# A change to a kernel

A Trainium2 kernel in raw Bass. Each change is traced through the code before it is run; then its result is given, and at the end why.

## The inputs

From the reference program:

~~~python
kernel_name = 'mk_gnn_resnorm_d4_gnn_r8_44db38'
~~~

The reference program's inputs, by name, type and shape:

~~~text
x: float32 [6250, 128]
src: int32 [100000]
dst: int32 [100000]
edge_attr_128: float32 [100000, 128]
edge_type_3: int32 [100000]
edge_weight: float32 [100000]
L0_gnn_u: float32 [64, 128]
L0_gnn_W0: float32 [128, 384]
L0_gnn_b0: float32 [128]
L0_gnn_W1: float32 [128, 128]
L0_gnn_b1: float32 [128]
L0_gnn_W2: float32 [128, 128]
L0_gnn_b2: float32 [128]
L0_gnn_g0: float32 [128]
L0_gnn_bt0: float32 [128]
L0_gnn_g1: float32 [128]
L0_gnn_bt1: float32 [128]
L0_gnn_g2: float32 [128]
L0_gnn_bt2: float32 [128]
L1_gnn_W: float32 [128, 128]
L1_gnn_b: float32 [128]
L2_gnn_Wmsg: float32 [3, 256, 128]
L2_gnn_bmsg: float32 [3, 128]
L2_gnn_Wupd: float32 [256, 128]
L2_gnn_bupd: float32 [128]
L2_gnn_gamma: float32 [128]
L2_gnn_beta: float32 [128]
L3_gnn_W: float32 [128, 128]
L3_gnn_b: float32 [128]
L3_gnn_gamma: float32 [128]
L3_gnn_beta: float32 [128]
~~~

## The kernel

This version passes the check below. Parts that the changes do not touch are left out, as marked.

~~~python
from contextlib import ExitStack
import concourse.bass as bass
from concourse import mybir
ALU = mybir.AluOpType
ACT = mybir.ActivationFunctionType
AX_X = mybir.AxisListType.X
F32 = mybir.dt.float32
BF16 = mybir.dt.bfloat16
I32 = mybir.dt.int32
U32 = mybir.dt.uint32
U8 = mybir.dt.uint8
DVE = mybir.EngineType.DVE
P = 128
N = 6250
E = 100000
D = 128
TYPES = 3
GROUPS = -(-N // P)
LAST = N - (GROUPS - 1) * P
STEP = 7
STEPS = GROUPS // STEP
SHIFT = 7
NO_NODE = 63 * P
BATCH = 10
SRING = 3
# ... lines 26 to 28 left out
COLS = MAIN + TAIL
ROUNDS = MAIN // (BATCH * SRING)
assert P * MAIN + TAIL_LANES * TAIL == E and ROUNDS * BATCH * SRING == MAIN
CH = 8
RING = 4
CHUNKS = 832
BATCHES = CHUNKS // CH
RROUNDS = BATCHES // RING
assert (E + GROUPS * (P - 1)) // P <= CHUNKS and RROUNDS * RING * CH == CHUNKS
ROW = D + 2
ONE, LANE1 = D, D + 1
PAY = 8
P_SRC, P_SRCT, P_LANE1, P_ONE, P_TYPE, P_W = 0, 1, 2, 3, 4, 7
# ... lines 42 to 48 stand in the diff
BN_COLS = 250
NBN = N // BN_COLS
def first_of(i):
    return isinstance(i, int) and i == 0
class Chain:
    def __init__(self, eng, sem):
        self.eng, self.sem, self.n, self.at = eng, sem, 0, None
    def mark(self, ins):
        self.n += 1
        ins.then_inc(self.sem, 1)
        return self.n if self.at is None else self.at + (self.n - self.start)
    def wait(self, value):
        self.eng.wait_ge(self.sem, value)
    def link(self, ins):
        self.wait(self.mark(ins))
    def enter(self, i, per):
        self.start, self.per, self.at = self.n, per, i * per + self.n
    def leave(self, turns):
        assert self.n - self.start == self.per, (self.n - self.start, self.per)
        self.n = self.start + self.per * turns
        self.at = None
def gnn_kernel(nc, x, src, dst, edge_attr, edge_type, edge_weight, u, W0, b0, W1, b1, W2, b2,
               g0, bt0, g1, bt1, g2, bt2, L1W, L1b, Wmsg, bmsg, Wupd, bupd, gam2, bet2,
               W3, b3, gam3, bet3, out):
    with ExitStack() as ctx:
        def sb(name, shape, dt=F32):
            return ctx.enter_context(nc.sbuf_tensor(name, shape, dt))
        def sem(name):
            return ctx.enter_context(nc.semaphore(name))
        def dram(name, shape, dt=F32):
            return nc.dram_tensor(name, shape, dt).ap()
        slots_src = dram("slots_src", [P, CHUNKS, ROW])
        slots_dst = dram("slots_dst", [P, CHUNKS, PAY])
# ... lines 82 to 86 left out
        X = sb("X", [P, GROUPS, D])
        A = sb("A", [P, GROUPS * D])
# ... lines 89 to 91 left out
        rows_raw = sb("rows_raw", [P, RING * CH * AW])
        zr = sb("zr", [P, STEP, D])
        zt = sb("zt", [P, STEP, D])
# ... lines 95 to 99 left out
        at_src = sb("at_src", [1, CHUNKS], I32)
        at_dst = sb("at_dst", [1, CHUNKS], I32)
        masks = masks_raw[:, :].bitcast(U8)[:, 0:GROUPS * COLS].rearrange("p (b c) -> p b c", c=COLS)
        sums_flat = masks_raw[:, 0:GROUPS * AW]
        sums = sums_flat.rearrange("p (g w) -> p g w", w=AW)
        onehot = masks_raw[:, GROUPS * AW:GROUPS * AW + 2 * CH * P].rearrange(
# ... lines 106 to 113 left out
        group_b = lists_raw[:, 8 * COLS:8 * COLS + COLS // 2].bitcast(BF16)
        slot_src, slot_dst = listed(9), listed(10)
        B = lists_raw[:, 0:GROUPS * D]
        At = A[:, :].rearrange("p (g d) -> p g d", d=D)
# ... lines 118 to 124 stand in the diff
        msgs = rows_raw[:, 0:STEP * TYPES * D].rearrange("p (j f) -> p j f", j=STEP)
        lane_ids = sb("lane_ids", [P, P])
        group_ids = sb("group_ids", [P, GROUPS])
        chunk_ids = sb("chunk_ids", [BATCHES, CH])
        ident = sb("ident", [P, P])
        before = sb("before", [P, P])
        ones = sb("ones", [P, P])
        eps_col = sb("eps_col", [P, 1])
        cnt = sb("cnt", [P, GROUPS])
        small = sb("small", [P, 6, GROUPS])
# ... lines 135 to 142 left out
        rstd = sb("rstd", [P, GROUPS])
        nmr = sb("nmr", [P, GROUPS])
        rcnt = sb("rcnt", [P, GROUPS])
        ctype = sb("ctype", [P, TYPES, GROUPS])
        dinv = sb("dinv", [P, GROUPS])
        deg = sb("deg", [P, 3, GROUPS])
        wraw = zt[:, 0:6, :]
        wT = sb("wT", [P, 6, D])
# ... lines 151 to 159 stand in the diff
        bn_c = sb("bn_c", [P, 3, 4])
        rowv = sb("rowv", [P, 5, D])
        ps = ctx.enter_context(nc.psum_tensor("ps", [P, 8, 512], F32))
        def bank(b, n=512):
            return ps[:, b, 0:n]
        keys_in, lists_in, x_in, w_in, tail_in = (sem(s) for s in (
            "keys_in", "lists_in", "x_in", "w_in", "tail_in"))
        zero_ready, zero_done, consts, gp_ones = (sem(s) for s in (
            "zero_ready", "zero_done", "consts", "gp_ones"))
        chain_sem = sem("vector_chain")
        pad_ready, masks_made, counted, counts_summed = (sem(s) for s in (
            "pad_ready", "masks_made", "counted", "counts_summed"))
        cols_ready, at_out, at_in = sem("cols_ready"), sem("at_out"), sem("at_in")
        slots_ready, pay_ready = sem("slots_ready"), sem("pay_ready")
        prep_in, prep_t, prep_out, bc_done, bc_copied, bias0_done, bias0_out = (sem(s) for s in (
            "prep_in", "prep_t", "prep_out", "bc_done", "bc_copied", "bias0_done", "bias0_out"))
        edge_rows_in = [sem(f"edge_rows_in{r}") for r in range(SRING)]
        staged_a, staged_b, staged_tail = sem("staged_a"), sem("staged_b"), sem("staged_tail")
        issued = sem("issued")
        scattered_a = [sem(f"scattered_a{r}") for r in range(SRING)]
        scattered_b = [sem(f"scattered_b{r}") for r in range(SRING)]
# ... lines 181 to 187 stand in the diff
        st = {s: {k: sem(f"{s}_{k}") for k in "ztcmr"} for s in
              ("mlp0", "mlp1", "mlp2", "x1", "f1", "g2", "h2", "f2", "g3", "f3")}
        bn_in = sem("bn_in")
        mv_done, sd_done = sem("mv_done"), sem("sd_done")
# ... lines 192 to 203 stand in the diff
        def tslot(j, base=0):
            return ps[:, base + j // 4, (j % 4) * D:(j % 4 + 1) * D]
# ... lines 206 to 210 left out
        def product(s, j, width):
            return ps[:, 4 * s + j // 2, (j % 2) * AW:(j % 2) * AW + width]
# ... lines 213 to 220 left out
        def row(v):
            return v.rearrange("(a d) -> a d", a=1)
# ... lines 223 to 226 left out
        def _(sp):
# ... lines 228 to 233 left out
            full, last = by_group(x)
# ... lines 235 to 237 left out
            for k, w in ((3, W1), (4, W2), (5, L1W)):
                sp.dma_start(wraw[:, k, :], w).then_inc(w_in, 16)
            for t in range(TYPES):
                for h in range(2):
                    sp.dma_start(wcat[:, TYPES * h + t, :], Wmsg[t, h * D:(h + 1) * D, :]).then_inc(w_in, 16)
            sp.dma_start(wcat[:, 6:8, :], Wupd.rearrange("(h i) o -> i h o", h=2)).then_inc(w_in, 16)
            sp.dma_start(w3[:, :], W3).then_inc(w_in, 16)
# ... lines 245 to 265 stand in the diff
                sp.dma_start(edge_rows[:, r, :, 0:D], attr_main[:, bass.ds(at, BATCH), :]).then_inc(
                    edge_rows_in[r], 16)
# ... lines 268 to 282 left out
            with sp.Fori(0, RROUNDS) as i:
                for r in range(RING):
                    sp.wait_ge(products, i * RING + (r + 1))
                    sp.dma_start(slot_rows[:, r, :, :],
                                 slots_src[:, bass.ds(i * (RING * CH) + r * CH, CH), :]).then_inc(
                        slot_rows_in[r], 16)
# ... lines 289 to 295 stand in the diff
                sp.wait_ge(st["g2"]["r"], i * STEP + (STEP + NEAR))
                sp.dma_start(msg_table[:, bass.ds(i * STEP, STEP), :], msgs).then_inc(msg_out, 16)
            with sp.Fori(0, STEPS) as i:
                sp.wait_ge(st["g3"]["r"], i + 1)
                sp.dma_start(z_table[:, bass.ds(i * STEP, STEP), :],
                             At[:, bass.ds(i * STEP, STEP), :]).then_inc(z_out, 16)
            sp.wait_ge(y_ready, GROUPS)
            full, last = by_group(out)
            sp.dma_start(full, X[:, 0:GROUPS - 1, :]).then_inc(y_out, 16)
            sp.dma_start(last, X[0:LAST, GROUPS - 1, :]).then_inc(y_out, 16)
            sp.wait_ge(y_out, 32)
# ... lines 307 to 312 stand in the diff
                      allow_small_or_imprecise_dtypes=True).then_inc(consts, 1)
            pool.iota(chunk_ids[:, :], [[1, CH]], base=0, channel_multiplier=CH,
                      allow_small_or_imprecise_dtypes=True).then_inc(consts, 1)
            pool.memset(ones[:, :], 1.0).then_inc(consts, 1)
            pool.memset(eps_col[:, :], EPS).then_inc(consts, 1)
            pool.wait_ge(consts, 5)
            pool.affine_select(out=ident[:, :], in_=ones[:, :], pattern=[[-1, P]], base=0,
# ... lines 320 to 329 stand in the diff
                    pool.sem_inc(issued, 1)
                    pool.wait_ge(edge_rows_in[r], i * 16 + 16)
                    pool.sem_inc(issued, 1)
# ... lines 333 to 341 left out
            def scatter_payloads(i, r):
                at = i * (SRING * BATCH) + r * BATCH
# ... lines 344 to 377 left out
            pool.wait_ge(st["f1"]["z"], GROUPS)
            pool.memset(sums_flat, 0.0).then_inc(sums_zero2, 1)
            pool.wait_ge(msg_out, 16 * STEPS)
            gather(msg_table.rearrange("p g (t d) -> (p g t) d", t=TYPES), 2)
            pool.wait_ge(st["f2"]["z"], GROUPS)
# ... lines 383 to 405 stand in the diff
                for j in range(STEP):
                    g = i * STEP + j
                    act.copy(zr[:, j, :], X[:, bass.ds(g, 1), :].rearrange("p a d -> p (a d)")).then_inc(
                        prep_in, 1)
                    act.wait_ge(xt_done, g + 1)
                    act.copy(A[:, bass.ds(g * D, D)], bank(6, D)).then_inc(xt_copied, 1)
            def stage_a(i, r):
                at = i * (SRING * BATCH) + r * BATCH
# ... lines 414 to 431 left out
            def copy_t(stage, i):
                act.wait_ge(st[stage]["t"], i + 1)
                act.copy(zt_flat, tslots()).then_inc(st[stage]["c"], 1)
# ... lines 435 to 453 left out
            def affine_cols(i):
                for j in range(STEP):
                    act.activation(zr[:, j, :], A[:, bass.ds((i * STEP + j) * D, D)], ACT.Identity,
                                   bias=bn_c[:, 2, 3:4], scale=bn_c[:, 2, 2:3]).then_inc(st["x1"]["z"], 1)
# ... lines 458 to 462 left out
            def ln_sqrt(k):
                act.wait_ge(mv_done, k)
                act.activation(sd[:, :], mv[:, 1, :], ACT.Sqrt,
                               bias=eps_col[:, :]).then_inc(sd_done, 1)
            def stage_gather(layer, i, r):
# ... lines 468 to 472 left out
                if layer == 1:
                    act.copy(node_rows[:, r, :, D:AW],
                             ordered[:, bass.ds(b * CH, CH), P_ONE:PAY]).then_inc(extras_ready, 1)
            def stage_rest(layer):
# ... lines 477 to 497 stand in the diff
            def copy_upd(i):
                for j in range(STEP):
                    act.wait_ge(st["h2"]["m"], i * STEP + (j + 1))
                    act.copy(Bt[:, bass.ds(i * STEP + j, 1), :].rearrange("p a d -> p (a d)"),
                             ps[:, WIDE_BANKS[j], TYPES * D:]).then_inc(upd_copied, 1)
            with act.Fori(0, STEPS - 1) as i:
                copy_upd(i)
                copy_t("h2", i + 1)
            copy_upd(STEPS - 1)
# ... lines 507 to 525 stand in the diff
                               B[:, bass.ds(i * (STEP * D), STEP * D)], ACT.Square).then_inc(sq_ready, 1)
            act.wait_ge(rowsd_in, 1)
            act.activation(rowv[:, 2, :], rowv[:, 1, :], ACT.Sqrt, bias=eps_col[:, :]).then_inc(rowsd_out, 1)
            ln_sqrt(5)
        @block.tensor
        def _(pe):
            def count_sums(k):
                pe.matmul(ps[:, 7, 0:GROUPS], before[:, :], cnt[:, :], start=True, stop=True)
                pe.matmul(ps[:, 7, 2 * GROUPS:3 * GROUPS], ones[:, :], cnt[:, :], start=True,
# ... lines 535 to 541 stand in the diff
                if k:
# ... lines 543 to 560 stand in the diff
                rows = slot_rows if q == 0 else node_rows
                with pe.Fori(0, RROUNDS) as i:
                    for r in range(RING):
                        b = i * RING + r
                        pe.wait_ge(onehot_ready, b + (q * BATCHES + 1))
                        pe.wait_ge(added, b * CH + (CH + q * CHUNKS))
                        if q == 1:
                            pe.wait_ge(extras_ready, b + 1)
                        if q == 0:
                            pe.wait_ge(slot_rows_in[r], i * 16 + 16)
                        else:
                            pe.wait_ge(gathered[r], i * (16 * CH) + ((q - 1) * RROUNDS + 1) * (16 * CH))
                        for j in range(CH):
                            ins = pe.matmul(product(r % 2, j, width), onehot[:, r % 2, j, :],
                                            rows[:, r, j, 0:width], start=True, stop=True)
                        ins.then_inc(products, 1)
            def turn(stage, i):
                for j in range(STEP):
                    pe.wait_ge(st[stage]["z"], i * STEP + (j + 1))
                    ins = pe.transpose(tslot(j), zr[:, j, :], ident[:, :])
                ins.then_inc(st[stage]["t"], 1)
# ... lines 582 to 612 left out
            def dense(stage, w, bias, i):
                pe.wait_ge(st[stage]["c"], i + 1)
                for j in range(STEP):
                    ins = pe.matmul(tslot(j, 2), zt[:, j, :], w, start=True, stop=bias is None)
                    if bias is not None:
                        ins = pe.matmul(tslot(j, 2), ones[0:1, :], bias, start=False, stop=True)
# ... lines 619 to 655 stand in the diff
                    pe.matmul(bank(b), ones[:, :], v[:, k * per:(k + 1) * per], start=(k == 0), stop=False,
                              skip_group_check=True)
                return pe.matmul(bank(b, D), ones[0:LAST, :], v[0:LAST, (GROUPS - 1) * D:GROUPS * D],
# ... lines 659 to 664 left out
        def _(dve):
            chain = Chain(dve, chain_sem)
            mark, link, wait = chain.mark, chain.link, chain.wait
            def tile(v, g):
                return v[:, bass.ds(g, 1), :].rearrange("p a d -> p (a d)")
# ... lines 670 to 679 left out
            def start_slots(k):
# ... lines 681 to 687 left out
                link(dve.scalar_tensor_tensor(out=small[:, 4, :], in0=small[:, 3, :], scalar=float(P),
                                              in1=ps[:, 7, 0:GROUPS], op0=ALU.mult, op1=ALU.add))
                link(dve.tensor_scalar(start_at[:, :], small[:, 4, :], -1.0, None, ALU.add))
                link(dve.tensor_tensor(below[:, :, :],
# ... lines 692 to 697 stand in the diff
                link(dve.memset(pos, 0.0))
                scans = []
                for g in range(GROUPS + 1):
# ... lines 701 to 705 left out
                    if g:
                        running, scanned = scans[g - 1]
                        wait(last if g > 1 else scanned)
                        last = mark(dve.copy_predicated(pos, masks[:, g - 1, :], running))
                wait(last)
                link(dve.tensor_copy(tmp_i, pos))
                link(dve.tensor_scalar(tmp2_i, tmp_i, P - 1, None, ALU.bitwise_and))
# ... lines 713 to 723 stand in the diff
            link(dve.scalar_tensor_tensor(out=pay[:, :, P_SRC], in0=tmp2_i, scalar=float(GROUPS), in1=tmp_i,
                                          op0=ALU.mult, op1=ALU.add))
            dve.wait_ge(counts_summed, 1)
            start_slots(0)
            link(rank(slot_src))
            dve.sem_inc(slots_ready, 1)
# ... lines 730 to 740 stand in the diff
            dve.scalar_tensor_tensor(out=pay[:, :, P_SRCT], in0=pay[:, :, P_SRC], scalar=float(TYPES),
                                     in1=type_i, op0=ALU.mult, op1=ALU.add)
            dve.memset(pay[:, :, P_ONE], 1.0)
# ... lines 744 to 794 stand in the diff
            def group_stats(v, i):
                for j in range(STEP):
                    g = i * STEP + j
                    dve.bn_stats(tile(stats, g), tile(v, g)).then_inc(stats_done, 1)
# ... lines 799 to 815 left out
            def normalised(to, v, g):
                return dve.tensor_scalar(to, tile(v, g), rstd[:, bass.ds(g, 1)], nmr[:, bass.ds(g, 1)],
                                         ALU.mult, ALU.add)
# ... lines 819 to 835 left out
            for k, stage in enumerate(("mlp0", "mlp1", "mlp2")):
# ... lines 837 to 847 left out
                ins = dve.tensor_tensor(c[:, 3:4], cols[:, 5 + 2 * k:6 + 2 * k], c[:, 1:2], ALU.subtract)
# ... lines 849 to 854 left out
            with dve.Fori(0, STEPS) as i:
                dve.wait_ge(st["x1"]["t"], i + 1)
                dve.tensor_tensor(step_of(X, i), step_of(X, i), grouped(tslots()), ALU.add).then_inc(
                    st["x1"]["r"], 1)
                dve.wait_ge(st["x1"]["r"], i + 1)
                group_stats(X, i)
            layer_norm_scale()
            with dve.Fori(0, STEPS) as i:
                for j in range(STEP):
# ... lines 864 to 869 stand in the diff
            mark(dve.tensor_scalar(sd[:, :], sums[:, :, D], 1.0, None, ALU.max))
            link(dve.tensor_scalar(deg[:, 0, :], sums[:, :, AW - 1], 1.0, None, ALU.add))
            mark(dve.tensor_scalar(deg[:, 1, :], deg[:, 0, :], 1e-30, None, ALU.max))
            link(dve.reciprocal(rcnt[:, :], sd[:, :]))
            dve.sem_inc(deg_ready, 1)
# ... lines 875 to 897 left out
            def normalised_operands(stage):
                def operands(i):
                    if not first_of(i):
                        dve.wait_ge(st[stage]["t"], i)
# ... lines 902 to 918 stand in the diff
            operands(1)
            g2_results(0)
            with dve.Fori(1, STEPS - 1) as i:
# ... lines 922 to 925 left out
            dve.sem_inc(st["h2"]["r"], NEAR)
# ... lines 927 to 931 left out
                    dve.tensor_copy(zr[:, j, :], tile(X, g)).then_inc(st["h2"]["z"], 1)
            def h2_results(i):
                for js in (range(0, 3), range(3, 6), range(6, 7)):
                    marks = {}
                    for t in range(TYPES):
                        for j in js:
# ... lines 938 to 943 left out
                            else:
                                wait(marks[j])
                                ins = dve.scalar_tensor_tensor(out=tile(At, g), in0=part, scalar=share,
# ... lines 947 to 949 left out
                                else:
                                    ins.then_inc(st["h2"]["r"], 1)
            h2_operands(0)
            with dve.Fori(0, STEPS - 1) as i:
                chain.enter(i, 2 * STEP)
                h2_operands(i + 1)
                h2_results(i)
# ... lines 957 to 962 stand in the diff
                if not first_of(i):
                    dve.wait_ge(st["f2"]["t"], i)
                for j in range(STEP):
                    g = i * STEP + j
                    dve.scalar_tensor_tensor(out=zr[:, j, :], in0=tile(sums, g)[:, 0:D],
                                             scalar=rcnt[:, bass.ds(g, 1)], in1=tile(At, g),
                                             op0=ALU.mult, op1=ALU.add).then_inc(st["f2"]["z"], 1)
            def f2_results(i):
                dve.wait_ge(st["f2"]["m"], i + 1)
                dve.tensor_tensor(step_of(Bt, i), grouped(tslots(2)), step_of(Bt, i), ALU.add).then_inc(
                    st["f2"]["r"], 1)
                dve.wait_ge(st["f2"]["r"], i + 1)
# ... lines 975 to 987 stand in the diff
                dve.wait_ge(gelu_done, i + 1)
                link(dve.scalar_tensor_tensor(out=step_of(X, i), in0=step_of(X, i), scalar=2.0,
                                              in1=step_of(Bt, i), op0=ALU.mult, op1=ALU.add))
# ... lines 991 to 1025 stand in the diff
            dve.wait_ge(sum_h, 1)
            over_banks(0, rowv[:, 0, :])
            with dve.Fori(0, STEPS) as i:
                dve.tensor_tensor(step_of(Bt, i), step_of(Bt, i), rowv[:, 0:1, :].broadcast_to([P, STEP, D]),
# ... lines 1030 to 1068 left out
~~~

## The check

Each version is built for the chip and then run in the instruction-level simulator with its race detector on. The run must end, and the outputs must be finite and agree with the reference within bounds. A version can fail by a data race, a semaphore race, a deadlock, NaN or inf, wrong values, a read of memory that it has not written, or a refusal by the build. The simulator fills memory that was never written with NaN and refuses most reads of bytes that still belong to an earlier tile. The race detector takes semaphore waits and drains, with what follows from them, as order. Queue order serves between TensorE's matmuls and transposes, except in the row-tile case below; on another engine it does not order a compute instruction's write after an earlier compute instruction's read, whatever the distance. It also counts as data races, when nothing orders them, two engines on one PSUM bank and 32-partition quadrant, reads included; two matmuls from different row tiles of one tiling mode into one bank and quadrant; and two Pool instructions in which different Q7 cores both read or both write the same 16 partitions, the cores being counted from each operand's start partition. A wait on an engine's compute instruction covers its earlier compute instructions. Most reads of SBUF or PSUM bytes last written under another tensor's name are refused, padding included.

## Change 1, to the kernel above

~~~diff
--- before.py
+++ after.py
@@ -42,7 +42,8 @@
 EXTRA = PAY - P_ONE
 AW = D + EXTRA
 HALF = STEP * P // 2
-ZCH = 32
+FULL = -(-E // P)
+COUNT_SPLIT = 4
 EPS = 1e-5
 NEAR = 3
 WIDE_BANKS = (2, 3, 4, 5, 6, 7, 5)
@@ -118,7 +119,7 @@
         Bt = B.rearrange("p (g d) -> p g d", d=D)
         pay = pay_raw[:, 0:COLS * PAY].rearrange("p (c w) -> p c w", w=PAY)
         ordered = pay_raw[:, :].rearrange("p (k w) -> p k w", w=PAY)
-        zeros = rows_raw[:, 0:ZCH * ROW]
+        zeros = rows_raw[:, 0:CHUNKS * PAY // 2]
         edge_rows = rows_raw[:, 0:SRING * BATCH * ROW].rearrange("p (s c w) -> p s c w", s=SRING, c=BATCH)
         slot_rows = rows_raw[:, 0:RING * CH * ROW].rearrange("p (s c w) -> p s c w", s=RING, c=CH)
         node_rows = rows_raw[:, :].rearrange("p (s c w) -> p s c w", s=RING, c=CH)
@@ -151,9 +152,11 @@
         wcat = sb("wcat", [P, 8, D])
         w3 = sb("w3", [P, D])
         cols = sb("cols", [P, 10])
-        brows = sb("brows", [1, 5 * D])
-        bc_src = sb("bc_src", [1, 5, D])
-        bc = sb("bc", [P, 5, D])
+        l1b_row = sb("l1b_row", [1, D])
+        bc_src = A[0:1, 0:9 * D]
+        bc = sb("bc", [P, 9, D])
+        zero_row = sb("zero_row", [P, ROW])
+        last_chunk = sb("last_chunk", [P, STEPS, STEP + 1], I32)
         bias0 = sb("bias0", [P, 1])
         bn_st = sb("bn_st", [P, NBN, 6])
         bn_mv = sb("bn_mv", [P, 2])
@@ -181,7 +184,7 @@
         tail_a, tail_b = sem("tail_a"), sem("tail_b")
         slot_rows_in = [sem(f"slot_rows_in{r}") for r in range(RING)]
         gathered = [sem(f"gathered{r}") for r in range(RING)]
-        ordered_in = sem("ordered_in")
+        first_in, ordered_in, last_zero = sem("first_in"), sem("ordered_in"), sem("last_zero")
         sums_zero = sem("sums_zero")
         onehot_ready, products, added = sem("onehot_ready"), sem("products"), sem("added")
         idx_ready, extras_ready = sem("idx_ready"), sem("extras_ready")
@@ -192,12 +195,13 @@
         bnsd_in, bnsd_out = sem("bnsd_in"), sem("bnsd_out")
         x1_ready, x1_out, msg_out, z_out, y_ready, y_out = (sem(s) for s in (
             "x1_ready", "x1_out", "msg_out", "z_out", "y_ready", "y_out"))
-        counted_dst, bn_applied, stats_done, x_normed, sums_zero2 = (sem(s) for s in (
-            "counted_dst", "bn_applied", "stats_done", "x_normed", "sums_zero2"))
+        counted_dve, bn_applied, stats_done, x_normed, sums_zero2 = (sem(s) for s in (
+            "counted_dve", "bn_applied", "stats_done", "x_normed", "sums_zero2"))
         xt_done, xt_copied, upd_copied = sem("xt_done"), sem("xt_copied"), sem("upd_copied")
         norm_ready, gelu_done = sem("norm_ready"), sem("gelu_done")
         deg_ready, deg_sd = sem("deg_ready"), sem("deg_sd")
         sum_h, sq_ready, sum_sq, dev_ready = (sem(s) for s in ("sum_h", "sq_ready", "sum_sq", "dev_ready"))
+        scale_ready, b_normed = sem("scale_ready"), sem("b_normed")
         raw_ready, relu_done = sem("raw_ready"), sem("relu_done")
         rowsd_in, rowsd_out = sem("rowsd_in"), sem("rowsd_out")
         block = ctx.enter_context(nc.Block())
@@ -245,21 +249,27 @@
             sp.dma_start(cols[:, 0:1], u[0:1, :].rearrange("a d -> d a")).then_inc(w_in, 16)
             for k, v in enumerate((b0, b1, b2, g0, bt0, g1, bt1, g2, bt2)):
                 sp.dma_start(cols[:, k + 1:k + 2], col(v)).then_inc(w_in, 16)
-            sp.dma_start(brows[0:1, 0:D], row(L1b)).then_inc(w_in, 16)
-            sp.dma_start(brows[0:1, D:4 * D], bmsg.rearrange("t d -> (t d)").rearrange(
-                "(a d) -> a d", a=1)).then_inc(w_in, 16)
-            sp.dma_start(brows[0:1, 4 * D:5 * D], row(bupd)).then_inc(w_in, 16)
-            for k, v in enumerate((gam2, bet2, b3, gam3, bet3)):
-                sp.dma_start(bc_src[0:1, k, :], row(v)).then_inc(w_in, 16)
+            sp.dma_start(l1b_row[0:1, :], row(L1b)).then_inc(w_in, 16)
+            for k, v in enumerate((gam2, bet2, b3, gam3, bet3, bmsg[0], bmsg[1], bmsg[2], bupd)):
+                sp.dma_start(bc_src[0:1, k * D:(k + 1) * D], row(v)).then_inc(w_in, 16)
             sp.dma_start(tail_rows[0:TAIL_LANES, :, 0:D], attr_tail).then_inc(tail_in, 16)
-            sp.wait_ge(zero_ready, 1)
-            zero_rows = zeros.rearrange("p (c w) -> p c w", w=ROW)
-            for k in range(CHUNKS // ZCH):
-                sp.dma_start(slots_src[:, k * ZCH:(k + 1) * ZCH, :], zero_rows).then_inc(zero_done, 16)
+            sp.wait_ge(zero_ready, 2)
             half = CHUNKS * PAY // 2
             for k in range(2):
                 sp.dma_start(slots_dst.rearrange("p c w -> p (c w)")[:, k * half:(k + 1) * half],
                              zeros[:, 0:half]).then_inc(zero_done, 16)
+            half = (CHUNKS - FULL) // 2
+            for k in range(2):
+                sp.dma_start(slots_src[:, FULL + k * half:FULL + (k + 1) * half, :],
+                             zeros[:, 0:half * ROW].rearrange("p (c w) -> p c w", w=ROW)).then_inc(zero_done, 16)
+            sp.wait_ge(cols_ready, 1)
+            with sp.Fori(0, STEPS) as i:
+                at = nc.values_load_multi_w_load_instructions(
+                    last_chunk[0:1, bass.ds(i, 1), 0:STEP].rearrange("p a j -> p (a j)"),
+                    engines=[mybir.EngineType.SP], min_val=0, max_val=CHUNKS - 1)[1]
+                for j in range(STEP):
+                    sp.dma_start(slots_src[:, bass.ds(at[j], 1), :].rearrange("p a w -> p (a w)"),
+                                 zero_row[:, :]).then_inc(last_zero, 16)
             sp.wait_ge(gp_ones, 1)
             def load_edge_rows(i, r):
                 at = i * (SRING * BATCH) + r * BATCH
@@ -289,7 +299,9 @@
             for r in range(SRING):
                 sp.wait_ge(scattered_b[r], 16 * BATCH * ROUNDS)
             sp.wait_ge(tail_b, 16 * TAIL)
-            sp.dma_start(ordered, slots_dst).then_inc(ordered_in, 16)
+            first = RING * CH
+            sp.dma_start(ordered[:, 0:first, :], slots_dst[:, 0:first, :]).then_inc(first_in, 16)
+            sp.dma_start(ordered[:, first:CHUNKS, :], slots_dst[:, first:CHUNKS, :]).then_inc(ordered_in, 16)
             sp.wait_ge(x1_ready, GROUPS)
             sp.dma_start(x1_table, X[:, :, :]).then_inc(x1_out, 16)
             with sp.Fori(0, STEPS) as i:
@@ -307,6 +319,7 @@
         @block.gpsimd
         def _(pool):
             pool.memset(zeros, 0.0).then_inc(zero_ready, 1)
+            pool.memset(zero_row[:, :], 0.0).then_inc(zero_ready, 1)
             pool.iota(group_ids[:, :], [[1, GROUPS]], base=0, channel_multiplier=0,
                       allow_small_or_imprecise_dtypes=True).then_inc(consts, 1)
             pool.iota(lane_ids[:, :], [[1, P]], base=1, channel_multiplier=0,
@@ -320,10 +333,12 @@
                                channel_multiplier=1, compare_op=ALU.is_equal, fill=0.0).then_inc(consts, 1)
             pool.affine_select(out=before[:, :], in_=ones[:, :], pattern=[[1, P]], base=0,
                                channel_multiplier=-1, compare_op=ALU.is_gt, fill=0.0).then_inc(consts, 1)
-            pool.wait_ge(zero_done, 16 * (CHUNKS // ZCH + 2))
+            pool.wait_ge(zero_done, 16 * 4)
             pool.memset(edge_rows[:, :, :, ONE:ONE + 1], 1.0).then_inc(gp_ones, 1)
             flat_src = slots_src.rearrange("p c w -> (p c) w")
             flat_dst = slots_dst.rearrange("p c w -> (p c) w")
+            pool.wait_ge(last_zero, 16 * GROUPS)
+            pool.sem_inc(issued, 1)
             with pool.Fori(0, ROUNDS) as i:
                 for r in range(SRING):
                     pool.wait_ge(staged_a, i * SRING + (r + 1))
@@ -383,23 +398,24 @@
             pool.memset(sums_flat, 0.0).then_inc(sums_zero2, 1)
             pool.wait_ge(z_out, 16 * STEPS)
             gather(z_table.rearrange("p g d -> (p g) d"), 3)
-        W_LOADS = 3 + 1 + 2 * TYPES + 1 + 1 + 10 + 3 + 5
+        W_LOADS = 1 + 3 + 2 * TYPES + 1 + 1 + 10 + 1 + 9
         @block.scalar
         def _(act):
             act.wait_ge(x_in, 32)
             with act.Fori(0, STEPS) as i:
-                for j in range(STEP):
-                    act.wait_ge(masks_made, i * STEP + (j + 1))
+                for j in range(COUNT_SPLIT, STEP):
+                    act.wait_ge(masks_made, i * (STEP - COUNT_SPLIT) + (j + 1 - COUNT_SPLIT))
                     mask = masks[:, bass.ds(i * STEP + j, 1), :].rearrange("p a c -> p (a c)")
                     act.activation(mask, mask, ACT.Copy, accum_out=cnt[:, bass.ds(i * STEP + j, 1)]).then_inc(counted, 1)
             act.wait_ge(w_in, 16 * W_LOADS)
             for k in range(6):
                 act.wait_ge(prep_t, k + 1)
                 act.copy(wT[:, k, :], bank(6, D)).then_inc(prep_out, 1)
-            act.wait_ge(bc_done, 1)
-            act.copy(bc[:, 0:4, :].rearrange("p k d -> p (k d)"), bank(6)).then_inc(bc_copied, 1)
-            act.wait_ge(bc_done, 2)
-            act.copy(bc[:, 4, :], bank(6, D)).then_inc(bc_copied, 1)
+            for k in range(3):
+                act.wait_ge(bc_done, k + 1)
+                n = min(4, 9 - 4 * k)
+                act.copy(bc[:, 4 * k:4 * k + n, :].rearrange("p k d -> p (k d)"), bank(6, n * D)).then_inc(
+                    bc_copied, 1)
             act.wait_ge(bias0_done, 1)
             act.activation(bias0[:, :], ps[:, 6, 0:1], ACT.Identity, bias=cols[:, 1:2]).then_inc(bias0_out, 1)
             with act.Fori(0, STEPS) as i:
@@ -477,21 +493,33 @@
                 with act.Fori(1, RROUNDS) as i:
                     for r in range(RING):
                         stage_gather(layer, i, r)
-            def copy_all(stage, per=1):
+            def copy_all(stage, per=1, then=None):
                 copy_t(stage, 0)
+                if then:
+                    then(0)
                 with act.Fori(0, STEPS - 1) as i:
                     act.wait_ge(st[stage]["m"], i * per + per)
                     copy_t(stage, i + 1)
+                    if then:
+                        then(i + 1)
+            def normalise(v, i, ready, count, done):
+                act.wait_ge(ready, i * count + count)
+                for j in range(STEP):
+                    g = i * STEP + j
+                    t = v[:, bass.ds(g, 1), :].rearrange("p a d -> p (a d)")
+                    act.activation(t, t, ACT.Identity, bias=nmr[:, bass.ds(g, 1)],
+                                   scale=rstd[:, bass.ds(g, 1)]).then_inc(done, 1)
             ln_sqrt(1)
-            act.wait_ge(ordered_in, 16)
+            act.wait_ge(first_in, 16)
             for r in range(RING):
                 stage_gather(1, 0, r)
+            act.wait_ge(ordered_in, 16)
             stage_rest(1)
             act.wait_ge(deg_ready, 1)
             act.activation(deg[:, 2, :], deg[:, 1, :], ACT.Sqrt).then_inc(deg_sd, 1)
             copy_all("f1")
             ln_sqrt(2)
-            copy_all("g2", STEP)
+            copy_all("g2", STEP, lambda i: normalise(X, i, st["g2"]["z"], STEP, x_normed))
             for r in range(RING):
                 stage_gather(2, 0, r)
             copy_t("h2", 0)
@@ -507,19 +535,42 @@
             stage_rest(2)
             copy_all("f2")
             ln_sqrt(3)
-            with act.Fori(0, STEPS) as i:
+            def gelu(i):
                 act.wait_ge(norm_ready, i + 1)
                 v = B[:, bass.ds(i * (STEP * D), STEP * D)]
                 act.activation(v, v, ACT.Gelu).then_inc(gelu_done, 1)
+            def normalise_b(i):
+                for j in range(STEP):
+                    g = i * STEP + j
+                    t = Bt[:, bass.ds(g, 1), :].rearrange("p a d -> p (a d)")
+                    ins = act.activation(t, t, ACT.Identity, bias=nmr[:, bass.ds(g, 1)],
+                                         scale=rstd[:, bass.ds(g, 1)])
+                ins.then_inc(b_normed, 1)
+            act.wait_ge(scale_ready, 1)
+            normalise_b(0)
+            with act.Fori(0, STEPS - 1) as i:
+                normalise_b(i + 1)
+                gelu(i)
+            gelu(STEPS - 1)
             ln_sqrt(4)
-            copy_all("g3")
+            with act.Fori(0, STEPS) as i:
+                normalise(X, i, st["g3"]["r"], 1, x_normed)
             for r in range(RING):
                 stage_gather(3, 0, r)
             stage_rest(3)
-            with act.Fori(0, STEPS) as i:
+            def relu_step(i):
                 act.wait_ge(raw_ready, i + 1)
                 v = B[:, bass.ds(i * (STEP * D), STEP * D)]
                 act.activation(v, v, ACT.Relu).then_inc(relu_done, 1)
+            copy_t("f3", 0)
+            act.wait_ge(st["f3"]["m"], 1)
+            copy_t("f3", 1)
+            with act.Fori(1, STEPS - 1) as i:
+                act.wait_ge(st["f3"]["m"], i + 1)
+                copy_t("f3", i + 1)
+                relu_step(i - 1)
+            relu_step(STEPS - 2)
+            relu_step(STEPS - 1)
             with act.Fori(0, STEPS) as i:
                 act.wait_ge(dev_ready, i + 1)
                 act.activation(A[:, bass.ds(i * (STEP * D), STEP * D)],
@@ -535,7 +586,8 @@
                           stop=True).then_inc(counts_summed, 1)
             pe.sem_inc(products, RING)
             pe.wait_ge(consts, 7)
-            pe.wait_ge(counted, GROUPS)
+            pe.wait_ge(counted, STEPS * (STEP - COUNT_SPLIT))
+            pe.wait_ge(counted_dve, STEPS * COUNT_SPLIT)
             count_sums(0)
             pe.wait_ge(w_in, 16 * W_LOADS)
             for k in range(6):
@@ -543,18 +595,20 @@
                     pe.wait_ge(prep_out, k)
                 pe.transpose(bank(6, D), wraw[:, k, :], ident[:, :]).then_inc(prep_t, 1)
             pe.wait_ge(prep_out, 6)
-            pe.matmul(bank(6), ones[0:1, :], bc_src[0:1, 0:4, :].rearrange("a k d -> a (k d)"),
-                      start=True, stop=True).then_inc(bc_done, 1)
-            pe.wait_ge(bc_copied, 1)
-            pe.matmul(bank(6, D), ones[0:1, :], bc_src[0:1, 4, :], start=True, stop=True).then_inc(bc_done, 1)
-            pe.wait_ge(bc_copied, 2)
+            for k in range(3):
+                n = min(4, 9 - 4 * k) * D
+                if k:
+                    pe.wait_ge(bc_copied, k)
+                pe.matmul(bank(6, n), ones[0:1, :], bc_src[0:1, 4 * k * D:4 * k * D + n],
+                          start=True, stop=True).then_inc(bc_done, 1)
+            pe.wait_ge(bc_copied, 3)
             pe.matmul(ps[:, 6, 0:1], wT[:, 2, :], cols[:, 0:1], start=True, stop=True).then_inc(bias0_done, 1)
             pe.wait_ge(bias0_out, 1)
             with pe.Fori(0, STEPS) as i:
                 for j in range(STEP):
                     pe.wait_ge(prep_in, i * STEP + (j + 1))
                     pe.transpose(bank(6, D), zr[:, j, :], ident[:, :]).then_inc(xt_done, 1)
-            pe.wait_ge(counted_dst, GROUPS)
+            pe.wait_ge(counted_dve, STEPS * COUNT_SPLIT + GROUPS)
             count_sums(1)
             def reduce(q):
                 width = ONE + 1 if q == 0 else AW if q == 1 else D
@@ -619,37 +673,37 @@
                 ins.then_inc(st[stage]["m"], 1)
             def dense_all(stage, w, bias=None):
                 turn(stage, 0)
-                with pe.Fori(0, STEPS - 1) as i:
+                pe.wait_ge(st[stage]["c"], 1)
+                turn(stage, 1)
+                dense(stage, w, bias, 0)
+                with pe.Fori(1, STEPS - 1) as i:
                     pe.wait_ge(st[stage]["c"], i + 1)
                     turn(stage, i + 1)
+                    pe.wait_ge(st[stage]["r"], i)
                     dense(stage, w, bias, i)
                 pe.wait_ge(st[stage]["r"], STEPS - 1)
                 dense(stage, w, bias, STEPS - 1)
-            def wide_all(stage, w, bias):
+            def wide_all(stage, w):
                 def wide(i):
                     pe.wait_ge(st[stage]["c"], i + 1)
                     for j in range(STEP):
                         g1 = i * STEP + (j + 1)
                         pe.wait_ge(st[stage]["r"], g1)
                         n = w.shape[1]
-                        ins = pe.matmul(bank(WIDE_BANKS[j], n), zt[:, j, :], w, start=True, stop=bias is None)
-                        if bias is not None:
-                            ins = pe.matmul(bank(WIDE_BANKS[j], n), ones[0:1, :], bias, start=False, stop=True)
-                        ins.then_inc(st[stage]["m"], 1)
+                        pe.matmul(bank(WIDE_BANKS[j], n), zt[:, j, :], w, start=True, stop=True).then_inc(st[stage]["m"], 1)
                 turn(stage, 0)
                 with pe.Fori(0, STEPS - 1) as i:
                     pe.wait_ge(st[stage]["c"], i + 1)
                     turn(stage, i + 1)
                     wide(i)
                 wide(STEPS - 1)
-            dense_all("f1", wT[:, 5, :], brows[0:1, 0:D])
-            wide_all("g2", wcat[:, 0:TYPES, :].rearrange("p k d -> p (k d)"), None)
-            wide_all("h2", wcat[:, TYPES:2 * TYPES + 1, :].rearrange("p k d -> p (k d)"),
-                     brows[0:1, D:5 * D])
+            dense_all("f1", wT[:, 5, :], l1b_row[0:1, :])
+            wide_all("g2", wcat[:, 0:TYPES, :].rearrange("p k d -> p (k d)"))
+            wide_all("h2", wcat[:, TYPES:2 * TYPES + 1, :].rearrange("p k d -> p (k d)"))
             reduce(2)
             dense_all("f2", wcat[:, 7, :])
-            dense_all("g3", w3[:, :])
             reduce(3)
+            dense_all("f3", w3[:, :])
             def over_nodes(b, v):
                 per = bank(b).shape[1]
                 for k in range((GROUPS - 1) * D // per):
@@ -692,6 +746,10 @@
                                        small[0:BATCHES, 2:3, :].broadcast_to([BATCHES, CH, GROUPS]),
                                        chunk_ids[:, :, None].broadcast_to([BATCHES, CH, GROUPS]), ALU.is_le))
                 link(dve.tensor_reduce(tile_of[:, :], below[:, :, :], AX_X, ALU.add))
+                if k == 0:
+                    dve.tensor_scalar(last_chunk[:, :, 0:STEP],
+                                      small[:, 2, :].rearrange("p (i j) -> p i j", j=STEP), -1.0, 0.0,
+                                      ALU.add, ALU.max)
                 dve.tensor_scalar(at_cols[:, k, :], tile_of[:, :], GROUPS - 1.0, float(AW), ALU.min,
                                   ALU.mult).then_inc(cols_ready, 1)
             def rank(slot):
@@ -713,11 +771,18 @@
                 link(dve.tensor_scalar(tmp_i, tmp_i, SHIFT, None, ALU.arith_shift_right))
                 return dve.scalar_tensor_tensor(out=slot, in0=tmp2_i, scalar=float(CHUNKS), in1=tmp_i,
                                                 op0=ALU.mult, op1=ALU.add)
+            def count_masks(i, js):
+                for j in js:
+                    g = i * STEP + j
+                    dve.tensor_scalar(tile(masks, g), group_b, group_ids[:, bass.ds(g, 1)], 0.0,
+                                      ALU.is_equal, ALU.add,
+                                      accum_out=cnt[:, bass.ds(g, 1)]).then_inc(counted_dve, 1)
             dve.wait_ge(keys_in, 32)
             dve.wait_ge(consts, 7)
             split_key(src_i, lane1_src)
             with dve.Fori(0, STEPS) as i:
-                for j in range(STEP):
+                count_masks(i, range(COUNT_SPLIT))
+                for j in range(COUNT_SPLIT, STEP):
                     g = i * STEP + j
                     dve.tensor_scalar(tile(masks, g), group_b, group_ids[:, bass.ds(g, 1)], None,
                                       ALU.is_equal).then_inc(masks_made, 1)
@@ -730,11 +795,7 @@
             dve.wait_ge(lists_in, 96)
             split_key(dst_i, pay[:, :, P_LANE1])
             with dve.Fori(0, STEPS) as i:
-                for j in range(STEP):
-                    g = i * STEP + j
-                    dve.tensor_scalar(tile(masks, g), group_b, group_ids[:, bass.ds(g, 1)], 0.0,
-                                      ALU.is_equal, ALU.add,
-                                      accum_out=cnt[:, bass.ds(g, 1)]).then_inc(counted_dst, 1)
+                count_masks(i, range(STEP))
             dve.wait_ge(counts_summed, 2)
             start_slots(1)
             link(rank(slot_dst))
@@ -744,51 +805,61 @@
             for t in range(TYPES):
                 dve.tensor_scalar(pay[:, :, P_TYPE + t], type_i, float(t), None, ALU.is_equal)
             dve.tensor_copy(pay[:, :, P_W], w_f).then_inc(pay_ready, 1)
-            def one_hots(q, i, r):
-                b = i * RING + r
-                s = r % 2
-                dve.wait_ge(products, b + (q * BATCHES + RING - 1))
-                if q == 0:
-                    dve.wait_ge(slot_rows_in[r % RING], i * 16 + (r // RING + 1) * 16)
-                    lane1 = slot_rows[:, r % RING, :, LANE1:LANE1 + 1]
-                else:
-                    lane1 = ordered[:, bass.ds(b * CH, CH), P_LANE1:P_LANE1 + 1]
-                if q < 3:
-                    dve.tensor_tensor(onehot[:, s, :, :], lane_ids[:, None, :].broadcast_to([P, CH, P]),
-                                      lane1.broadcast_to([P, CH, P]), ALU.is_equal).then_inc(onehot_ready, 1)
-                    return
+            def reduce(q):
+                width = ONE + 1 if q == 0 else AW if q == 1 else D
+                def one_hot(i, r, j):
+                    s, to = r % 2, onehot[:, r % 2, j, :]
+                    if j == 0:
+                        dve.wait_ge(products, i * RING + (q * BATCHES + r + RING - 1))
+                        if q == 0:
+                            dve.wait_ge(slot_rows_in[r % RING], i * 16 + (r // RING + 1) * 16)
+                    if q == 0:
+                        ins = dve.tensor_scalar(to, lane_ids[:, :], slot_rows[:, r % RING, j, LANE1:LANE1 + 1],
+                                                None, ALU.is_equal)
+                    else:
+                        edge = ordered[:, bass.ds(i * (RING * CH) + (r * CH + j), 1), :].rearrange(
+                            "p a w -> p (a w)")
+                        lane1, weight = edge[:, P_LANE1:P_LANE1 + 1], edge[:, P_W:P_W + 1]
+                        if q < 3:
+                            ins = dve.tensor_scalar(to, lane_ids[:, :], lane1, None, ALU.is_equal)
+                        else:
+                            ins = dve.tensor_scalar(to, lane_ids[:, :], lane1, weight, ALU.is_equal, ALU.mult)
+                    if j == CH - 1:
+                        ins.then_inc(onehot_ready, 1)
+                def batch(i, r, ahead=True):
+                    b = i * RING + r
+                    at = nc.values_load_multi_w_load_instructions(
+                        (at_src if q == 0 else at_dst)[0:1, bass.ds(b * CH, CH)], engines=[DVE],
+                        min_val=0, max_val=(GROUPS - 1) * AW)[1]
+                    if ahead:
+                        for j in range(CH // 2):
+                            one_hot(i, r + 1, j)
+                    dve.wait_ge(products, b + (q * BATCHES + RING + 1))
+                    for j in range(CH):
+                        dve.wait_ge(added, b * CH + (2 * CH + q * CHUNKS + j))
+                        to = sums_flat[:, bass.ds(at[j], width)]
+                        dve.tensor_tensor(to, to, product(r % 2, j, width), ALU.add).then_inc(added, 1)
+                        if ahead and j < CH // 2:
+                            one_hot(i, r + 1, CH // 2 + j)
                 for j in range(CH):
-                    edge = ordered[:, bass.ds(b * CH + j, 1), :].rearrange("p a w -> p (a w)")
-                    ins = dve.tensor_scalar(onehot[:, s, j, :], lane_ids[:, :], edge[:, P_LANE1:P_LANE1 + 1],
-                                            edge[:, P_W:P_W + 1], ALU.is_equal, ALU.mult)
-                ins.then_inc(onehot_ready, 1)
-            def add_sums(q, i, r):
-                b = i * RING + r
-                width = ONE + 1 if q == 0 else AW if q == 1 else D
-                at = nc.values_load_multi_w_load_instructions(
-                    (at_src if q == 0 else at_dst)[0:1, bass.ds(b * CH, CH)], engines=[DVE],
-                    min_val=0, max_val=(GROUPS - 1) * AW)[1]
-                dve.wait_ge(products, b + (q * BATCHES + RING + 1))
-                for j in range(CH):
-                    dve.wait_ge(added, b * CH + (2 * CH + q * CHUNKS + j))
-                    to = sums_flat[:, bass.ds(at[j], width)]
-                    dve.tensor_tensor(to, to, product(r % 2, j, width), ALU.add).then_inc(added, 1)
-            def reduce(q):
-                one_hots(q, 0, 0)
+                    one_hot(0, 0, j)
                 with dve.Fori(0, RROUNDS - 1) as i:
                     for r in range(RING):
-                        one_hots(q, i, r + 1)
-                        add_sums(q, i, r)
+                        batch(i, r)
                 for r in range(RING):
-                    if r < RING - 1:
-                        one_hots(q, RROUNDS - 1, r + 1)
-                    add_sums(q, RROUNDS - 1, r)
+                    batch(RROUNDS - 1, r, r < RING - 1)
                 dve.wait_ge(added, 2 * CH + (q + 1) * CHUNKS)
-            def each_step(first, then):
+            def each_step(first, then, per=0):
                 first(0)
-                with dve.Fori(0, STEPS - 1) as i:
+                first(1)
+                with dve.Fori(1, STEPS - 1) as i:
+                    if per:
+                        chain.enter(i - 1, per)
                     first(i + 1)
-                    then(i)
+                    then(i - 1)
+                    if per:
+                        chain.leave(STEPS - 2)
+                then(STEPS - 2)
                 then(STEPS - 1)
             def step_of(v, i):
                 return v[:, bass.ds(i * STEP, STEP), :]
@@ -864,6 +935,7 @@
                     g = i * STEP + j
                     normalised(tile(X, g), X, g).then_inc(x1_ready, 1)
             dve.wait_ge(x1_ready, GROUPS)
+            dve.wait_ge(first_in, 16)
             dve.wait_ge(ordered_in, 16)
             dve.wait_ge(sums_zero, 1)
             reduce(1)
@@ -902,17 +974,15 @@
                     for j in range(STEP):
                         g = i * STEP + j
                         normalised(zr[:, j, :], X, g).then_inc(st[stage]["z"], 1)
-                    for j in range(STEP):
-                        g = i * STEP + j
-                        dve.wait_ge(st[stage]["z"], g + 1)
-                        normalised(tile(X, g), X, g).then_inc(x_normed, 1)
                 return operands
             def g2_results(i):
                 if not first_of(i):
                     dve.wait_ge(msg_out, i * 16)
                 for j in range(STEP):
                     dve.wait_ge(st["g2"]["m"], i * STEP + (j + 1))
-                    dve.tensor_copy(msgs[:, j, :], bank(WIDE_BANKS[j], TYPES * D)).then_inc(st["g2"]["r"], 1)
+                    dve.tensor_tensor(msgs[:, j, :], bank(WIDE_BANKS[j], TYPES * D),
+                                      bc[:, 5:8, :].rearrange("p k d -> p (k d)"), ALU.add).then_inc(
+                        st["g2"]["r"], 1)
             dve.sem_inc(st["g2"]["r"], NEAR)
             operands = normalised_operands("g2")
             operands(0)
@@ -957,6 +1027,7 @@
                 chain.leave(STEPS - 1)
             h2_results(STEPS - 1)
             dve.wait_ge(st["h2"]["r"], NEAR + GROUPS)
+            link(dve.tensor_tensor(Bt, Bt, bc[:, 8:9, :].broadcast_to([P, GROUPS, D]), ALU.add))
             dve.wait_ge(sums_zero2, 1)
             reduce(2)
             def f2_operands(i):
@@ -975,13 +1046,11 @@
                 group_stats(Bt, i)
             each_step(f2_operands, f2_results)
             layer_norm_scale()
+            dve.sem_inc(scale_ready, 1)
             def bcast(k):
                 return bc[:, k:k + 1, :].broadcast_to([P, STEP, D])
             def norm_affine(i):
-                for j in range(STEP):
-                    g = i * STEP + j
-                    last = mark(normalised(tile(Bt, g), Bt, g))
-                wait(last)
+                dve.wait_ge(b_normed, i + 1)
                 link(dve.tensor_tensor(step_of(Bt, i), step_of(Bt, i), bcast(0), ALU.mult))
                 dve.tensor_tensor(step_of(Bt, i), step_of(Bt, i), bcast(1), ALU.add).then_inc(norm_ready, 1)
             def add_gelu(i):
@@ -991,35 +1060,41 @@
                 group_stats(X, i)
             norm_affine(0)
             with dve.Fori(0, STEPS - 1) as i:
-                chain.enter(i, STEP + 2)
+                chain.enter(i, 2)
                 norm_affine(i + 1)
                 add_gelu(i)
                 chain.leave(STEPS - 1)
             add_gelu(STEPS - 1)
             layer_norm_scale()
-            def g3_results(i):
-                dve.wait_ge(st["g3"]["m"], i + 1)
-                for j in range(STEP):
-                    g = i * STEP + j
-                    ins = dve.tensor_scalar(tile(At, g), tslot(j, 2), dinv[:, bass.ds(g, 1)], None, ALU.mult)
+            mark(dve.tensor_tensor(small[:, 0, :], rstd[:, :], dinv[:, :], ALU.mult))
+            link(dve.tensor_tensor(small[:, 1, :], nmr[:, :], dinv[:, :], ALU.mult))
+            with dve.Fori(0, STEPS) as i:
+                for j in range(STEP):
+                    g = i * STEP + j
+                    ins = dve.tensor_scalar(tile(At, g), tile(X, g), small[:, 0, bass.ds(g, 1)],
+                                            small[:, 1, bass.ds(g, 1)], ALU.mult, ALU.add)
                 ins.then_inc(st["g3"]["r"], 1)
-            each_step(normalised_operands("g3"), g3_results)
             dve.wait_ge(x_normed, 2 * GROUPS)
             dve.wait_ge(st["g3"]["r"], STEPS)
             link(dve.tensor_tensor(X[:, :, :], X[:, :, :], bc[:, 4:5, :].broadcast_to([P, GROUPS, D]), ALU.add))
             dve.wait_ge(sums_zero2, 2)
             reduce(3)
-            with dve.Fori(0, STEPS) as i:
-                chain.enter(i, STEP + 1)
-                link(dve.tensor_tensor(step_of(Bt, i), step_of(sums, i)[:, :, 0:D], step_of(At, i), ALU.add))
-                for j in range(STEP):
-                    g = i * STEP + j
-                    last = mark(dve.scalar_tensor_tensor(out=tile(Bt, g), in0=tile(Bt, g),
+            def f3_operands(i):
+                if not first_of(i):
+                    dve.wait_ge(st["f3"]["t"], i)
+                dve.tensor_tensor(zr[:, :, :], step_of(sums, i)[:, :, 0:D], step_of(At, i), ALU.add).then_inc(
+                    st["f3"]["z"], STEP)
+            def f3_results(i):
+                dve.wait_ge(st["f3"]["m"], i + 1)
+                for j in range(STEP):
+                    g = i * STEP + j
+                    last = mark(dve.scalar_tensor_tensor(out=tile(Bt, g), in0=tslot(j, 2),
                                                          scalar=dinv[:, bass.ds(g, 1)], in1=bc[:, 2, :],
                                                          op0=ALU.mult, op1=ALU.add))
                 wait(last)
-                chain.leave(STEPS)
+                dve.sem_inc(st["f3"]["r"], 1)
                 dve.sem_inc(raw_ready, 1)
+            each_step(f3_operands, f3_results, STEP)
             def over_banks(b, to):
                 link(dve.tensor_reduce(to, bank(b).rearrange("p (k d) -> p d k", k=4), AX_X, ALU.add))
                 link(dve.tensor_scalar(to, to, 1.0 / N, None, ALU.mult))
~~~

### Trace

1. Hunks in order.
- Constants: `ZCH` goes; `FULL = 782` and `COUNT_SPLIT = 4` arrive.
- `zeros` becomes 3328 columns of `rows_raw`.
- `bc_src` moves into `A[0:1, 0:1152]`; `bc` grows to 9 rows; `l1b_row`, `zero_row`, `last_chunk` are new.
- Semaphores: `first_in`, `last_zero`, `counted_dve`, `scale_ready`, `b_normed`.
- SP: nine bias loads, fewer zero fills, a register-addressed zero loop, a split `ordered` load.
- Pool: memset of `zero_row`, waits on `zero_done` 64 and `last_zero`.
- ACT: counts j 4..6, three `bc` copies, in-place normalising of X and Bt, `f3` copies, Relu interleaved.
- PE: new count waits, three `bc` matmuls, `dense_all` reordered, biases gone from the wide stages, `g3` replaced by `f3` after `reduce(3)`.
- DVE: `last_chunk`, `count_masks`, interleaved one-hots, `each_step` two ahead, W3 applied after aggregation.

2. Space and loads. Removed: `brows` and the old `bc_src`, 5120 bytes. Added: 512 + 2048 + 520 + 224 = 3304. The total shrinks. `W_LOADS` = 1+3+6+1+1+10+1+9 = 32. The old 30 implies one unseen load, and the visible loads now make 31, so 32 agrees.

3. Are `bc_src` bytes in A overwritten early? PE reads them in three matmuls (512, 512, 128 columns). ACT writes A only in `xt_copied`, after `act.wait_ge(bc_done, k + 1)` with k = 2. Closed. PE reuses bank 6 only after `bc_copied` k.

4. Counting. First loop: DVE adds 28 to `counted_dve` and ACT 21 to `counted`. ACT's wait for i=0, j=4 is 1, and for i=6, j=6 it is 18+3 = 21. PE waits 21 and 28. The second loop starts after DVE's wait on `counts_summed`, then PE waits 28+49. No other increment can meet 28. `cnt` is rewritten only after the sums have read it.

5. What must be zero in `slots_src`? A slot is lane*CHUNKS + chunk. Each group's chunks are full but its last. The ends are `small[:, 2, :]` (used in `tile_of` with `is_le`), so end − 1 is the last chunk. Total used chunks T = Σ ceil(n_g/128) ≥ 782, so chunks below 782 are full or a last chunk, and those above come from two fills: half = 25, chunks 782–806 and 807–831. Source columns: 25*130 = 3250 ≤ 3328. Values are complete.

6. Are those zero writes ordered among themselves? SP issues
`sp.dma_start(slots_src[:, FULL + k * half:...` with `.then_inc(zero_done, 16)`, then only `sp.wait_ge(cols_ready, 1)`, then
`sp.dma_start(slots_src[:, bass.ds(at[j], 1), :]...` with `.then_inc(last_zero, 16)`.
For group 48, at = T − 1. With 49 groups averaging about half a chunk of padding, T is about 781 + 24 = 805, so at is about 804, inside 782–806. Both DMAs write chunk 804 on all lanes.

7. Does some chain carry `zero_done` to SP? Its only printed waiter is Pool, `pool.wait_ge(zero_done, 16 * 4)`, which leads to `gp_ones`. SP waits for `gp_ones` after the loop. `cols_ready` comes from DVE after `counts_summed`, from PE after `consts`, `counted` and `counted_dve`, from ACT after `x_in` and `masks_made`. Pool's `consts` increments precede its `zero_done` wait. Nothing there passes through `zero_done`. The Trainium skill's DMA page says two DMAs on one queue are not ordered: a later one may land its write first, and only a wait on the full completion count orders them. Both write zero, so values survive, but two writes to the same DRAM bytes stand unordered. The overlap needs T > 782, which random groups give practically always.

8. Pool's scatters wait both `zero_done` 64 and `last_zero` 784, so they are ordered after all zeros. The added `pool.sem_inc(issued, 1)` follows the wait/sem_inc pattern of the loop; any waiter on `issued` is left out.

9. One-hots. Batch b waits products ≥ b + 3 + 104q, which with the initial 4 means batch b−2 is done, so its slot is free. `onehot_ready` rises only at j = 7, covering the earlier seven. `added` keeps its own sequence. `first` = 32 chunks matches ACT's four early gathers, and DVE waits for both loads.

10. `each_step` with `dense_all`. PE: turn 0, c1, turn 1, dense 0; i=1: c2, turn 2, r1, dense 1. DVE: first 0, first 1 (t1), then i=1: first 2 (t2), then 0 (m1, r1). ACT: c1, m1, c2. No cycle. At i=5, dense 5 gives m6; the tail waits r6, supplied by then(5). Banks 2–3 are rewritten only after r. The f3 chain has 7 marks per turn over 5 turns, as `leave(STEPS - 2)` says. Whether left-out MLP lines use `each_step` cannot be seen.

11. ACT normalising. X in g2 is overwritten after z reaches 7(i+1), which covers DVE's reads. In g3 it follows `st["g3"]["r"]`, and DVE waits `x_normed` 98. For Bt, `scale_ready` follows `layer_norm_scale()`, whose end is left out; old code read `rstd` right after it. `norm_affine` plus `add_gelu` make two marks, matching `enter(i, 2)`.

12. Algebra. bmsg added per message, then averaged with `rcnt`, equals the former type shares. bupd is added to Bt once. W3 commutes with the weighted sum. `f3_operands` uses `then_inc(..., STEP)`, a compute increment of 7; the Trainium skill's constraint list says compute semaphores go by 1, yet whether the builder refuses it is not shown, so this stays a lesser doubt.

13. Weighing. The surest fault is step 6: the bulk zero fill and the last-chunk zero DMA overlap in `slots_src` with no wait between. It arises on nearly every input and is met early. The forecast is a data race, with the remaining doubt being whether the detector counts same-queue DMA writes.

Verdict before the run: it fails with a data race (chance of passing: 36 in 100).

### Result

The version failed with a data race.

~~~text
RaceCondition: Single-core race (core 0)
WRITE(slots_src) without proper synchronization with prior op WRITE(slots_src) that updates zero_done to 48, but this WRITE only waited on zero_done >= 0. Both are SDMA packets (numbered per (queue, engine) ring, over the whole run, in the order their producers registered them): prior is packets on HWDGE queue of SP (qSPDynamicHW) engines 0,1,2,3,4,5,6,7,8,9,10,11,12,13,14,15 (#45 on engine 0); current is packets on HWDGE queue of SP (qSPDynamicHW) engines 0,1,2,3,4,5,6,7,8,9,10,11,12,13,14,15 (#94 on engine 0): same ring (engine 0), but no packet from #45 up to (not including) #94 carries DMB [cut]
Prior Instruction I-99 :  SP DMACopy out=[dt.float32@slots_src_set+101660:[[108160, 128], [1, 3250]]] in=[dt.float32@rows_raw_set:[[4256, 128], [1, 3250]]] queue=qSPDynamicHW mode=Copy oob_is_err=True cce_op=AluOpType.bypass single_packet=False ant_dge_precooked=True  update:S[zero_done]+=16
Current Instruction I-206 :  SP DMACopy out=[dt.float32@slots_src_set:R[SP_tmp_204][[108160, 128], [1, 130]], R64[SP_bcreg1_lo:SP_bcreg1_hi]] in=[dt.float32@zero_row_set:[[130, 128], [1, 130]], R64[SP_bcreg1_lo:SP_bcreg1_hi]] queue=qSPDynamicHW mode=Copy oob_is_err=True cce_op=AluOpType.bypass single_packet=False ant_dge_precooked=True  update:S[last_zero]+=16
~~~

## Trying a fix

Step 6 found this. Prior I-99 is the fill at offset 101660 = 782 * 130, raising zero_done to 48; current I-206 zeroes a register-chosen chunk with last_zero. The message is cut after DMB. SP must wait for all four fills, 64, covering the second half too.

~~~diff
--- before.py
+++ after.py
@@ -263,4 +263,5 @@
                 sp.dma_start(slots_src[:, FULL + k * half:FULL + (k + 1) * half, :],
                              zeros[:, 0:half * ROW].rearrange("p (c w) -> p c w", w=ROW)).then_inc(zero_done, 16)
+            sp.wait_ge(zero_done, 16 * 4)
             sp.wait_ge(cols_ready, 1)
             with sp.Fori(0, STEPS) as i:
~~~

The four fills, all issued before the wait, give 64, so every last-chunk write comes after both bulk writes. No cycle arises: the fills need zero_ready 2, which Pool raises before any wait of its own. The 49 last-chunk writes hit distinct chunks while every group holds an edge. No space or count changes. The risk is a later fault that this early stop hid, in the new f3 stage, the in-place normalising or left-out lines. Chance of passing: 72 in 100.

The patched version passed the check.

The run confirms that the wait for 64 closes the race and that no later fault shows in this check; the patched version was not run on a chip. It cures the fault and keeps the whole change. It gives up the overlap of the last-chunk zeroing with the four fills, the two of `slots_dst` included, which share `zero_done`. The same wait just after `sp.wait_ge(cols_ready, 1)` would order the writes as well.

## Why change 1 failed

The deciding rule is in the Trainium skill's DMA page: one ring does not order two DMAs' writes, and only a wait on the full completion count does. Before the change the fills of `slots_src` were disjoint, so they needed no order among themselves, and Pool's wait on `zero_done` put them before the scatters.

On a chip the values look unharmed: both DMAs write zeros, and Pool's scatters follow its waits on both semaphores.

The trace in hindsight. Steps 6 and 7 decided it and hold: the register-addressed chunk can lie inside a bulk fill of `slots_src`, and nothing on the way to `cols_ready` carries `zero_done`.

Step 3 is false in "ACT writes A only in `xt_copied`": the later Square activation also writes `A[:, bass.ds(i * (STEP * D), STEP * D)]`, though long after `bc_src` is read. The other numbers recount: 3304 bytes, 32 loads, 28, 77, 98 and 784.

The result settles that same-queue DMA writes to the same bytes without a wait between them count as a race. The patched version keeps the `then_inc(..., STEP)` doubted in step 12, so the build accepts it. Steps 5, 8, 10 and 11 leaned partly on left-out lines; step 6's chunk 804 is an estimate.

To carry over. When a second DMA, register-addressed or not, may rewrite part of what an earlier DMA fills, check that a wait for the fill's full completion count comes before the second DMA, on its issuing engine or through a chain of waits that reaches it; one queue, or equal data, is not that order.
